# A change to a kernel

A Trainium2 kernel in Tile. Each change is traced through the code before it is run; then its result is given, and at the end why.

## The inputs

From the reference program:

~~~python
kernel_name = 'mk_gps_d1_gnn_r8_cf39e1'
~~~

The reference program's inputs, by name, type and shape:

~~~text
x: float32 [12500, 256]
src: int32 [200000]
dst: int32 [200000]
edge_weight: float32 [200000]
L0_gnn_W: float32 [256, 256]
L0_gnn_b: float32 [256]
L0_mix_Wqkv: float32 [1536, 256]
L0_mix_Wout: float32 [256, 512]
L0_mix_bout: float32 [256]
L0_ffn_gate_w: float32 [256, 8]
L0_ffn_gate_b: float32 [8]
L0_ffn_w1: float32 [8, 256, 1024]
L0_ffn_b1: float32 [8, 1024]
L0_ffn_w2: float32 [8, 1024, 256]
L0_ffn_b2: float32 [8, 256]
~~~

## The kernel

This version passes the check below. Parts that the changes do not touch are left out, as marked.

~~~python
from contextlib import ExitStack
import concourse.bass as bass
import concourse.tile as tile
from concourse import mybir
from concourse.bass import ds
from concourse._compat import with_exitstack
F32 = mybir.dt.float32
F32R = mybir.dt.float32r
BF = mybir.dt.bfloat16
I32 = mybir.dt.int32
AF = mybir.ActivationFunctionType
OP = mybir.AluOpType
AX = mybir.AxisListType
PSUM = bass.MemoryType.PSUM
DRAM = bass.MemoryType.DRAM
Off = bass.IndirectOffsetOnAxis
N, D, NE = 12500, 256, 200000
H, DH = 8, 64
E, F, CAP = 8, 1024, 1954
EPS = 1e-5
B = 125
NB = -(-N // B)
NL = N - (NB - 1) * B
NP = NB * B
R = 128
NT = -(-N // R)
RL = N - (NT - 1) * R
NS = -(-NB // 4) * 4
EB = 125
EC = NE // EB
CT = 16
NCH = EC // CT
RCS = (20, 30, 40, 48)
RC = RCS[-1]
KW = 6
CH = (0, 9, 28, 52, NCH)
TB = (0, 1, 4, 8)
OWN = (15, 16)
SH = 2
LCAP = (max(OWN) + SH) * 128
LROW = LCAP + RC
LRR = -(-NS * LROW // (64 * RC)) * 64 * RC
GP = 6
RW = D + 4
ES = 2048
JR = 256
NOJOB = E * ES
RBR = NOJOB + JR
W = 4
WAVES = ((4, 2), (5, 2), (6, 2), (6, 2), (7, 2), (10, 2), (13, 2), (16, 2), (19, 2), (22, 2))
WEND = 8
HOT = 4096.0
BIG = 1.0e6
FMAX = 3.4028234663852886e38
MAGIC = 12582912.0
@with_exitstack
def gps_layer(ctx: ExitStack, tc: tile.TileContext, x, src, dst, ew, gW, gb, Wqkv, Wout, bout,
              gate_w, gate_b, w1, b1, w2, b2, out):
    nc = tc.nc
    V, S, G, T, SY = nc.vector, nc.scalar, nc.gpsimd, nc.tensor, nc.sync
    ctx.enter_context(tc.manual_schedule())
    cst = ctx.enter_context(tc.tile_pool(name="cst", bufs=1))
    dram = ctx.enter_context(tc.tile_pool(name="dram", bufs=1, space=DRAM))
    xn_d = dram.tile([NT * R, D], F32, name="xn_d")
# ... lines 65 to 73 left out
    G.iota(dif, pattern=[[1, 128]], base=0, channel_multiplier=-1)
    ident = cst.tile([128, 128], F32, name="ident")
    V.tensor_scalar(ident, dif, 0.0, None, op0=OP.is_equal)
    anti = cst.tile([128, 128], F32, name="anti")
    G.iota(dif, pattern=[[1, 128]], base=-127, channel_multiplier=1)
    V.tensor_scalar(anti, dif, 0.0, None, op0=OP.is_equal)
    G.iota(dif, pattern=[[1, 128]], base=0, channel_multiplier=-1)
# ... lines 81 to 83 left out
    V.tensor_scalar(lows, dif, 0.0, None, op0=OP.is_gt)
    V.scalar_tensor_tensor(lows, identb, HOT, lows, op0=OP.mult, op1=OP.add)
    lowi = cst.tile([128, 128], BF, name="lowi")
    V.tensor_scalar(lowi, dif, 0.0, None, op0=OP.is_ge)
    onesb = cst.tile([128, 128], BF, name="onesb")
    V.memset(onesb, 1.0)
    iof = cst.tile([128, 128], F32, name="iof")
    G.iota(iof, pattern=[[1, 128]], base=0, channel_multiplier=0, allow_small_or_imprecise_dtypes=True)
    io4 = cst.tile([128, 128, 4], BF, name="io4")
    V.tensor_copy(io4, iof[:, :, None].to_broadcast([128, 128, 4]))
    ut_i = cst.tile([128, CT, CT + 1], I32, name="ut_i")
    G.iota(ut_i, pattern=[[-1, CT], [1, CT + 1]], base=0, channel_multiplier=0)
    U = cst.tile([128, CT, CT + 1], BF, name="U")
    V.tensor_scalar(U, ut_i, 0.0, None, op0=OP.is_gt)
    brow = cst.tile([2, 2, D], F32, name="brow")
    for k, a in enumerate((gb, bout)):
        SY.dma_start(brow[:, k], bcast(a, 2, D))
# ... lines 101 to 106 left out
    V.tensor_tensor(brow[:, 1], brow[:, 0], bh, op=OP.subtract)
    V.tensor_tensor(brow[:, 0], bh, brow[:, 1], op=OP.subtract)
# ... lines 109 to 115 left out
    def split(hi, lo, v):
        S.activation(hi, v, AF.Copy)
        V.tensor_tensor(lo, v, hi, op=OP.subtract)
    def half(lo, h, l, v):
        if lo:
            V.tensor_tensor(l, v, h, op=OP.subtract)
        else:
            S.activation(h, v, AF.Copy)
    HL = ((0, 0), (0, 1), (1, 0))
    def mul3(p, lhs, rhs, first=True, last=True):
        for i, (h, k) in enumerate(HL):
            for c in range(2):
                T.matmul(p, lhs(h, c), rhs(k, c), start=(first and i == 0 and c == 0), stop=(last and i == 2 and c == 1))
    Mw = cst.tile([128, 2, 2, D], F32R, name="Mw")
    ga = ctx.enter_context(tc.tile_pool(name="ga", bufs=2))
    zr = ga.tile([128, 512], F32, name="zr", bufs=1)
    G.memset(zr, 0.0)
    def zero_fill(v):
        v = v.rearrange("a b -> (a b)").rearrange("(p q) -> p q", p=128)
        per = v.shape[1]
        z = zr if v.dtype == F32 else zr.bitcast(v.dtype)
        w = z.shape[1]
        for q in range(0, per, w):
            n = min(per, q + w) - q
            SY.dma_start(v[:, q:q + n], z[:, :n])
# ... lines 141 to 146 left out
    with tc.tile_pool(name="ep0", bufs=1) as ep0:
# ... lines 148 to 150 left out
        SY.dma_start(si, src.rearrange("(p c) -> p c", p=EB))
        SY.dma_start(di, dst.rearrange("(p c) -> p c", p=EB))
        SY.dma_start(wv, ew.rearrange("(p c) -> p c", p=EB))
# ... lines 154 to 157 left out
        V.tensor_scalar(sb, sf, 1.0 / B, -(B - 1) / (2 * B), op0=OP.mult, op1=OP.add)
        V.tensor_scalar(sb, sb, MAGIC, None, op0=OP.add)
        V.tensor_scalar(sb, sb, MAGIC, None, op0=OP.subtract)
        V.tensor_copy(sbh, sb)
        V.scalar_tensor_tensor(kw[:, 2], sb, -float(B), sf, op0=OP.mult, op1=OP.add)
        V.tensor_scalar(dh, di, 7, None, op0=OP.logical_shift_right)
        V.tensor_copy(kw[:, 0], dh)
        V.tensor_scalar(di, di, 127, None, op0=OP.bitwise_and)
        V.tensor_copy(kw[:, 1], di)
        S.activation(kw[:, 3], wv, AF.Copy)
        G.tensor_tensor(wv, wv, kw[:, 3], op=OP.subtract)
        S.activation(kw[:, 4], wv, AF.Copy)
        G.tensor_tensor(wv, wv, kw[:, 4], op=OP.subtract)
        S.activation(kw[:, 5], wv, AF.Copy)
    for _ in zero_fill(L_d):
# ... lines 173 to 177 left out
    G.iota(odd, pattern=[[1, 1]], base=0, channel_multiplier=1)
    V.tensor_scalar(odd, odd, 1, None, op0=OP.bitwise_and)
    V.tensor_scalar(owned, odd, 128.0 * (OWN[1] - OWN[0]), 128.0 * OWN[0], op0=OP.mult, op1=OP.add)
    lbase = cst.tile([NS, 1], F32, name="lbase")
    G.iota(lbase, pattern=[[1, 1]], base=0, channel_multiplier=KW * LROW, allow_small_or_imprecise_dtypes=True)
# ... lines 183 to 197 left out
    now = dict(P=0.0, E=0.0, V=0.0, A=0.0)
# ... lines 199 to 201 left out
    def sort_one(c):
# ... lines 203 to 205 left out
        V.tensor_tensor(d["O"], io4[:EB, None, :NS].to_broadcast([EB, 4, NS, 4]), wide(sbh[:, cs], NS),
                        op=OP.is_equal)
    def sort_hot(c):
        d = C[c]
        d["pf"] = sps.tile([NS, CT + 1], F32, name="pq")
        for t in range(CT):
            T.matmul(d["pf"], d["O"][:, t // 4, :, t % 4], U[:EB, t, :], start=(t == 0), stop=(t == CT - 1))
        d["oi"] = so.tile([NS, 1], I32, name="oi", bufs=6)
        of = so.tile([NS, 1], F32, name="of")
        V.tensor_scalar(of, cnt[:, 0:1], float(LCAP), float(KW), op0=OP.min, op1=OP.mult)
        V.tensor_add(d["oi"], of, lbase)
    def sort_sum(c):
        d = C[c]
        pf = d.pop("pf")
        d["cc"] = so.tile([NS, CT], BF, name="cc")
        S.activation(d["cc"], pf[:, :CT], AF.Copy)
        d["ck"] = so.tile([NS, 4], F32, name="ck")
        S.activation(d["ck"], pf[:, 4::4], AF.Copy)
    def sort_add(c):
        ck = C[c].pop("ck")
        V.tensor_add(cnt[:, 0:1], cnt[:, 0:1], ck[:, 3:4])
        V.tensor_tensor(cnt[:, 1:5], cnt[:, 1:5], ck, op=OP.max)
        if c + 1 in CH[1:len(TB)]:
            V.tensor_scalar(cnt[:, 0:1], cnt[:, 0:1], 128.0 * TB[CH.index(c + 1)], None, op0=OP.max)
    def sort_count(c, g):
        d = C[c]
        pc = d["pc", g] = sps.tile([EB, 4, NS], F32, name="pc")
        T.matmul(pc, lows[:EB, :EB], d["O"][:, g].rearrange("p s t -> p t s"), start=True, stop=False)
        for t in range(4):
            T.matmul(pc[:, t, :], d["cc"][:, 4 * g + t:4 * g + t + 1].to_broadcast([NS, EB]),
                     identb[:NS, :NS], start=False, stop=(t == 3))
    def by_sum(c, g):
        return c >= CH[1] and g < NA
    def sort_mask(c, g):
        d = C[c]
        if g == 0:
            d["rk"] = so.tile([EB, CT], BF, name="rk")
            if NA < 4 or c < CH[1]:
                d["cb"] = so.tile([EB, 4, NS, 4], BF, name="cb")
        pc = d.pop(("pc", g))
        if not by_sum(c, g):
            S.activation(d["cb"][:, g].rearrange("p s t -> p t s"), pc, AF.Relu, bias=nhot[:EB])
# ... lines 248 to 250 left out
        for t in range(4):
            S.activation(junk, pc[:, t], AF.Relu, bias=nhot[:EB], accum_out=d["ra"][:, 4 * g + t:4 * g + t + 1])
    def sort_fold(c):
        d = C[c]
        a = sum(by_sum(c, g) for g in range(4))
        if a < 4:
            cb = d.pop("cb")
            d["f2"] = so.tile([EB, 4, NS // 2, 4], BF, name="f2")
            V.tensor_tensor(d["f2"][:, a:], cb[:, a:, :NS // 2], cb[:, a:, NS // 2:], op=OP.add)
    def sort_rank(c):
        d = C[c]
        a = sum(by_sum(c, g) for g in range(4))
        if a:
            V.tensor_copy(d["rk"][:, :4 * a], d.pop("ra"))
        if a == 4:
            return
        f2 = d.pop("f2")
        f4 = so.tile([EB, 4, NS // 4, 4], BF, name="f4")
        V.tensor_tensor(f4[:, a:], f2[:, a:, :NS // 4], f2[:, a:, NS // 4:], op=OP.add)
        with nc.allow_low_precision("one term of the sum is not zero"):
            V.tensor_reduce(d["rk"].rearrange("p (g t) -> p g t", t=4)[:, a:], f4[:, a:].rearrange("p g s t -> p g t s"),
                            axis=AX.X, op=OP.add)
    def sort_hit(c):
        d = C[c]
        d["R"] = so.tile([EB, 4, RC, 4], BF, name="R")
        V.tensor_tensor(d["R"], io4[:EB, None, :RC].to_broadcast([EB, 4, RC, 4]), wide(d["rk"], RC), op=OP.is_equal)
# ... lines 277 to 282 left out
    def sort_place(c, g):
# ... lines 284 to 286 left out
        for t in range(4):
            T.matmul(d["pm"][:, :, :RCS[g]], d["O"][:, g, :, t], d["Rm", g][:, :, :, t], start=(g == 0 and t == 0),
                     stop=(g == 3 and t == 3), skip_group_check=True)
    def sort_take(c):
        d = C[c]
        d["ms"] = so.tile([NS, RC, KW], BF, name="ms", bufs=3)
        S.activation(d["ms"].rearrange("p r k -> p k r"), d.pop("pm"), AF.Copy)
    def sort_store(c):
        d = C.pop(c)
        G.indirect_dma_start(out=L_d[:, :], out_offset=Off(ap=d["oi"][:, :1], axis=1),
                             in_=d["ms"].rearrange("p a b -> p (a b)"), in_offset=None)
        now["P"] += 1045
# ... lines 299 to 311 left out
    def sort_gen():
        sort_one(0)
        for i in range(NCH + 3):
            for s, st in enumerate(STEPS):
# ... lines 316 to 320 left out
    with tc.tile_pool(name="zp", bufs=2) as zp:
        xg, mv, rs, xn = {}, {}, {}, {}
        XA = 5
        def ln_load(g):
            nb = min(4, NT - g)
            xg[g] = zp.tile([R, 4, D], F32, name="xg", bufs=XA + 1)
            if g + nb < NT:
                SY.dma_start(xg[g][:, :nb], x[g * R:(g + nb) * R].rearrange("(b p) d -> p b d", p=R))
                return
            V.memset(xg[g][:, nb - 1], 0.0)
            if nb > 1:
                SY.dma_start(xg[g][:, :nb - 1], x[g * R:(NT - 1) * R].rearrange("(b p) d -> p b d", p=R))
            SY.dma_start(xg[g][:RL, nb - 1], x[(NT - 1) * R:])
        def ln_stats(g):
# ... lines 335 to 342 left out
            S.activation(rs[g][:, 0, :nb], mv[g][:, :nb, 1], AF.Sqrt, bias=epsc[:R])
        def ln_norm(g):
            nb = min(4, NT - g)
            r = rs.pop(g)
            V.reciprocal(r[:, 0, :nb], r[:, 0, :nb])
            V.scalar_tensor_tensor(r[:, 1, :nb], mv.pop(g)[:, :nb, 0], -1.0, r[:, 0, :nb], op0=OP.mult, op1=OP.mult)
            xn = zp.tile([R, 4, D], F32, name="xn")
            for b in range(nb):
                S.activation(xn[:, b], xg[g][:, b], AF.Identity, bias=r[:, 1, b:b + 1], scale=r[:, 0, b:b + 1])
            xg.pop(g)
            SY.dma_start(xn_d[g * R:(g + nb) * R].rearrange("(b p) d -> p b d", p=R), xn[:, :nb])
# ... lines 354 to 366 left out
        next(zg)
        for a, v in ((wg, gW.rearrange("(a p) c -> p a c", p=128)), (wo, Wout.rearrange("(a p) c -> p a c", p=128)),
                     (Wq, Wqkv[0:512].rearrange("(a p) c -> p a c", p=128)),
                     (wkv, Wqkv[512:1536].rearrange("(a p) c -> p a c", p=128)),
                     (b1r, b1.rearrange("e (f p) -> (e f) p", p=128)), (b2r, b2)):
            SY.dma_start(a, v)
        sdone0 = lns = 0
        for k, _ in sg:
            sdone0 += 1
            if k == CH[1]:
                break
            while lns < 58 * sdone0 / (8 * CH[1]):
                lns += 1
                next(zg, None)
        for _ in zg:
            pass
    at = wcst.enter_context(tc.tile_pool(name="at", bufs=2, side="right"))
# ... lines 384 to 394 stand in the diff
            if c:
                now[k] = max(now[k], now["P"]) + c
    def fits(cost):
        return all(now[k] <= now["P"] + FT for k, c in zip("EVA", cost) if c)
    class Stream:
        def __init__(self, gen):
            self.gen, self.done, self.ready = gen, False, 0
        def step(self):
            c = next(self.gen, "end")
            if c == "end":
                self.done = True
                return False
            if c is None:
                return False
            spend(c)
            self.ready = max([now[k] for k, v in zip("EVA", c) if v] + [now["P"]])
            return True
    def own(k, u):
        return (TB[k + 1] if k + 1 < len(TB) else OWN[u]) - TB[k]
    def pair_tiles(k):
        return [(u, t) for u in range(2) for t in range(own(k, u))] + [(2, t) for t in range(SH) if k + 1 == len(TB)]
    LE = GP * 2 * max(OWN[u] - TB[-1] for u in range(2))
    def pairs_of(k):
        return min(2 * GP, LE // (2 * max(own(k, u) for u in range(2))))
    def table(k, q, name, dt, *last):
        n = 1
        for a in last:
            n *= a
        t = ga.tile([128, LE * n], dt, name=name)
        tw = max(own(k, u) for u in range(2))
        t = t[:, :pairs_of(k) * 2 * tw * n]
        v = t.rearrange("p (a u t k) -> p a u t k", u=2, t=tw, k=n) if last else t.rearrange("p (a u t) -> p a u t", u=2, t=tw)
        ml[k, name, q] = v
        return v
    def lists(k, q):
        gp = pairs_of(k)
        ng = min(gp, NB // 2 - q * gp)
        mt = table(k, q, "mt", BF, KW)
        for u in range(2):
            tb = own(k, u)
            lv = bass.AP(tensor=L_d.tensor, offset=L_d.offset + ((2 * q * gp + u) * LROW + TB[k] * 128) * KW,
                         ap=[[KW * tb, 128], [2 * KW * LROW, ng], [1, KW * tb]])
            SY.dma_start(mt[:, :ng, u, :tb].rearrange("p a b c -> p a (b c)"), lv)
    def parts(k, q):
        gp = pairs_of(k)
        ng = min(gp, NB // 2 - q * gp)
        mt = ml[k, "mt", q]
        ds_ = table(k, q, "dst", I32)
        sl = table(k, q, "sl", F32)
        wt = table(k, q, "wt", F32)
        views = [(slice(0, 1), own(k, 0)), (slice(1, 2), own(k, 1))]
        if own(k, 0) == own(k, 1):
            views = [(slice(0, 2), own(k, 0))]
        for u, tb in views:
            entry(mt[:, :ng, u, :tb], ds_[:, :ng, u, :tb], sl[:, :ng, u, :tb], wt[:, :ng, u, :tb])
            spend((0, 600, 0))
    def entry(m, row, pos, w):
        V.scalar_tensor_tensor(row, m[..., 0], 128.0, m[..., 1], op0=OP.mult, op1=OP.add)
        V.tensor_tensor(w, m[..., 3], m[..., 4], op=OP.add)
        V.tensor_copy(pos, m[..., 2])
        V.tensor_tensor(w, w, m[..., 5], op=OP.add)
    def shared_lists():
        for u in range(2):
            ml["sm", u] = ga.tile([128, NB // 2, SH, KW], BF, name=f"sm{u}", bufs=1)
            lv = bass.AP(tensor=L_d.tensor, offset=L_d.offset + (u * LROW + OWN[u] * 128) * KW,
                         ap=[[KW * SH, 128], [2 * KW * LROW, NB // 2], [1, KW * SH]])
            SY.dma_start(ml["sm", u].rearrange("p a b c -> p a (b c)"), lv)
    def shared_parts():
        e = []
        for u in range(2):
            e.append(ga.tile([128, NB // 2, SH, 3], F32, name=f"se{u}", bufs=1))
            entry(ml["sm", u], *(e[u][:, :, :, i] for i in range(3)))
        p = aps.tile([128, NB // 2, SH, 3], F32, name="acc", bufs=2)
        T.matmul(p.rearrange("p a b c -> p (a b c)"), anti, e[1].rearrange("p a b c -> p (a b c)"), start=True, stop=True)
        S.activation(e[1], p, AF.Copy)
        ml["sd"] = ga.tile([128, NB // 2, SH], I32, name="sds", bufs=1)
        V.tensor_tensor(ml["sd"], e[0][:, :, :, 0], e[1][:, :, ::-1, 0], op=OP.add)
        V.tensor_tensor(e[0][:, :, :, 1], e[0][:, :, :, 1], e[1][:, :, ::-1, 1], op=OP.add)
        ml["se"] = e
    def tile_of(k, i):
        l = pair_tiles(k)
        p, r = divmod(i, len(l))
# ... lines 477 to 503 stand in the diff
        return pre.setdefault((k, i), bool(TWICE) and k == len(TB) - 1 and i % TWICE[1] < TWICE[0] and not ag.done
                              and tile_of(k, i)[2] < 2)
    def weigh(k, i, lo):
        if not twice(k, i):
            return
# ... lines 509 to 599 stand in the diff
        cent = wp.tile([128, 128], F32, name="cent")
        V.tensor_copy(cent, ident)
        for h in range(2):
            hs = slice(h * 64, h * 64 + 64)
            V.tensor_scalar(cent[hs, hs], cent[hs, hs], -1.0 / DH, None, op0=OP.add)
        for a in range(8):
            p = aps.tile([128, 2, 128], F32, name="kvp")
            for c in range(2):
                T.matmul(p[:, c, :], wkv[:, a, c * 128:(c + 1) * 128], cent, start=True, stop=True)
            split(WkvT[:, 0, :, a * 128:(a + 1) * 128], WkvT[:, 1, :, a * 128:(a + 1) * 128], p)
            yield (440, 400, 400)
        for a in range(2):
            p = aps.tile([128, 2, 128], F32, name="kvp")
            for c in range(2):
                T.transpose(p[:, c, :], wg[:, a, c * 128:(c + 1) * 128], ident)
            split(WgT[:, 0, :, a * 128:(a + 1) * 128], WgT[:, 1, :, a * 128:(a + 1) * 128], p)
            yield (250, 400, 400)
        for a in range(4):
            p = aps.tile([128, 2, 128], F32, name="kvp")
            for c in range(2):
                T.transpose(p[:, c, :], wo[:, c, a * 128:(a + 1) * 128], ident)
            S.activation(WoT[:, a, :], p.rearrange("p a b -> p (a b)"), AF.Copy)
            yield (250, 0, 400)
        pb = aps.tile([128, 2, 128], F32, name="kvp")
        T.transpose(pb[:, 0, :64], b1r, ident[:64, :64])
        b1t = wp.tile([128, E, F // 128], F32, name="b1t")
        S.activation(b1t.rearrange("p a b -> p (a b)"), pb[:, 0, :64], AF.Copy)
        SY.dma_start(b1_d.rearrange("e p f -> p e f"), b1t)
        b2h = wp.tile([E, 2, D], F32R, name="b2h")
        split(b2h[:, 0], b2h[:, 1], b2r)
        SY.dma_start(b2_d, b2h.bitcast(F32))
        yield (150, 300, 500)
        dots = aps.tile([128, 4, 128], F32, name="dots")
        xa, xt, sq, kv, ss = {}, {}, {}, {}, {}
        def load(b):
            xa[b] = at.tile([R, D], F32, name="xa", bufs=4)
            SY.dma_start(xa[b], xn_d[b * R:(b + 1) * R])
        def wide():
            return "x" in px
        def turn(b):
            p = px[b] = px["x"].tile([128, 2, R], F32, name="py" if b % 2 else "pl") if wide() else aps.tile(
                [128, 2, R], F32, name="kvp")
            a = xa.pop(b)
            for c in range(2):
                T.transpose(p[:, c, :], a[:, c * 128:(c + 1) * 128], ident)
        def high(b):
            xt[b] = at.tile([128, 2, 2, R], F32R, name="axt", bufs=3)
            S.activation(xt[b][:, 0], px[b], AF.Copy)
        def low(b):
            V.tensor_tensor(xt[b][:, 1], px.pop(b), xt[b][:, 0], op=OP.subtract)
            SY.dma_start(xt_d[b], xt[b].rearrange("p h a r -> p (h a r)").bitcast(F32))
        pk = {}
        def project(b, u):
            p = pk[b, u] = (px["x"] if u and wide() else aps).tile([R, 512], F32, name="kvp")
            mul3(p, lambda h, c: xt[b][:, h, c, :], lambda h, c: WkvT[:, h, c, u * 512:(u + 1) * 512])
            if u:
                del xt[b]
        def read(b, u):
            p = pk.pop((b, u))
            if u == 0:
                kv[b] = at.tile([R, 2, 512], F32, name="kv", bufs=3)
                sq[b] = at.tile([R, 16, DH], F32, name="sq")
            S.activation(sq[b][:, u * 8:u * 8 + 8, :].rearrange("p a b -> p (a b)"), p, AF.Square)
            S.activation(kv[b][:, u], p, AF.Copy)
        def var(b):
            ss[b] = at.tile([R, 16], F32, name="ss")
            V.tensor_reduce(ss[b], sq.pop(b), axis=AX.X, op=OP.add)
            V.tensor_scalar(ss[b], ss[b], 1.0 / DH, EPS, op0=OP.mult, op1=OP.add)
            V.tensor_tensor(ss[b][:, :8], ss[b][:, :8], ss[b][:, 8:], op=OP.mult)
        def root(b):
            S.activation(ss[b][:, :8], ss[b][:, :8], AF.Sqrt)
        def scale(b):
            s = ss.pop(b)
# ... lines 673 to 675 left out
        def dot(b):
            k = kv.pop(b)
            for h in range(4):
                hs = slice(h * 128, h * 128 + 128)
                T.matmul(dots[:, h, :], k[:, 0, hs], k[:, 1, hs], start=(b == 0 and h == 0),
                         stop=(b == NT - 1 and h == 3), skip_group_check=True)
# ... lines 682 to 685 left out
        for i in range(-2, NT + 2):
# ... lines 687 to 692 left out
            if is_tile(i - 2):
                scale(i - 2)
# ... lines 695 to 739 left out
        db = at.tile([128, 4, 128], F32, name="sq")
        V.memset(db, 0.0)
        for u in range(2):
            us = slice(u * 64, u * 64 + 64)
            S.activation(db[us, :, us], dots[us, :, us], AF.Copy, scale=1.0 / N)
        Tt = at.tile([128, 4, D], F32, name="kv", bufs=3)
        yield (0, 0, 0)
        for h in range(4):
            p = aps.tile([128, D], F32, name="kvp")
            T.matmul(p, db[:, h, :], Wq[:, h, :], start=True, stop=True)
            S.activation(Tt[:, h, :], p, AF.Copy)
            yield (440, 0, 0)
        for c in range(2):
            p = aps.tile([128, D], F32, name="kvp")
            for h in range(4):
                T.matmul(p, Tt[:, h, c * 128:(c + 1) * 128], WoT[:, h, :], start=(h == 0), stop=(h == 3))
            split(Mw[:, 0, c, :], Mw[:, 1, c, :], p)
            yield (1750, 300, 300)
    ag = Stream(attn_gen())
# ... lines 759 to 778 stand in the diff
    ov = so.tile([NS, 5], F32, name="ov")
    for h in range(4):
        V.tensor_scalar(ov[:, h:h + 1], cnt[:, 1 + h:2 + h], float(RCS[h]), 128.0 * SH + 1, op0=OP.is_gt, op1=OP.mult)
    V.tensor_tensor(ov[:, 4:5], cnt[:, 0:1], owned, op=OP.subtract)
    V.tensor_scalar(ov[:, 4:5], ov[:, 4:5], 0.0, None, op0=OP.max)
    po = sps.tile([5, NS], F32, name="pq")
    T.matmul(po, ov, ident[:NS, :NS], start=True, stop=True)
    ps = so.tile([5, NS // 2], F32, name="ps")
    V.tensor_reduce(ps, po.rearrange("p (a b) -> p a b", b=2), axis=AX.X, op=OP.add)
    o1 = so.tile([5, 1], F32, name="o1")
    V.tensor_reduce(o1, ps, axis=AX.X, op=OP.max)
    po2 = sps.tile([1, 5], F32, name="pq")
    T.matmul(po2, o1, ident[:5, :5], start=True, stop=True)
    o2 = so.tile([1, 1], F32, name="o2")
    V.tensor_reduce(o2, po2, axis=AX.X, op=OP.max)
    bad = cst.tile([1, 1], I32, name="bad")
# ... lines 795 to 797 left out
    with tc.If(badv > 0):
        with tc.tile_pool(name="fb", bufs=1) as fb, tc.tile_pool(name="fbp", bufs=1, space=PSUM) as fbp:
            for v in (L_d, h_d):
                for _ in zero_fill(v):
                    pass
            with tc.For_i(0, EC) as i:
# ... lines 804 to 806 left out
                for t, a in ((s_i, src), (d_i, dst), (w_i, ew)):
                    SY.dma_start(t, a.rearrange("(c p) -> c p", p=EB)[ds(i, 1), :].rearrange("c p -> p c"))
                m = fb.tile([EB, D], F32, name="m")
                G.indirect_dma_start(out=m, out_offset=None, in_=xn_d[:, :], in_offset=Off(ap=d_i[:, :1], axis=0))
# ... lines 811 to 814 left out
                T.matmul(pe, s_f.to_broadcast([EB, EB]), ident[:EB, :EB], start=True, stop=True)
                eq = fb.tile([EB, EB], F32, name="eq")
                V.tensor_scalar(eq, pe, s_f, None, op0=OP.is_equal)
                pq = fbp.tile([EB, D], F32, name="pq")
                T.matmul(pq, eq, m, start=True, stop=True)
# ... lines 820 to 823 left out
                V.tensor_reduce(du, low, axis=AX.X, op=OP.add)
# ... lines 825 to 828 left out
                G.indirect_dma_start(out=cur, out_offset=None, in_=h_d[:, :], in_offset=Off(ap=s_i[:, :1], axis=0))
                V.tensor_add(cur, cur, pq)
                G.indirect_dma_start(out=h_d[:, :], out_offset=Off(ap=w_x[:, :1], axis=0), in_=cur, in_offset=None,
                                     bounds_check=N - 1, oob_is_err=False)
    rp = ctx.enter_context(tc.tile_pool(name="rp", bufs=2))
# ... lines 834 to 836 left out
    SY.dma_start(gwt, gate_w.rearrange("(a p) e -> p a e", p=128))
    gbt = rp.tile([128, E], F32, name="gbt", bufs=1)
    SY.dma_start(gbt, bcast(gate_b, 128, E))
    rev = rp.tile([128, E], F32, name="rev", bufs=1)
    V.tensor_scalar(rev, iof[:, :E], -1.0, float(E), op0=OP.mult, op1=OP.add)
    lim = rp.tile([128, E], F32, name="lim", bufs=1)
    V.tensor_scalar(lim, iof[:, :E], float(ES), float(CAP), op0=OP.mult, op1=OP.add)
    base = rp.tile([128, E], F32, name="base", bufs=1)
    V.tensor_scalar(base, iof[:, :E], float(ES), -1.0, op0=OP.mult, op1=OP.add)
    tok = rp.tile([128, 1], F32, name="tok", bufs=1)
    G.iota(tok, pattern=[[1, 1]], base=1, channel_multiplier=1, allow_small_or_imprecise_dtypes=True)
    there = rp.tile([128, 1], F32, name="there", bufs=1)
    V.tensor_scalar(there, tok, float(RL), None, op0=OP.is_le)
    RG = 4
    NG = -(-NT // RG)
    A = {}
# ... lines 853 to 862 left out
    def load_rows(i, k):
        v = h_d if k == "h" else x
        e = A[k, i] = rp.tile([R, 2, D], F32, name=k)
        if 2 * i + 2 < NT:
            SY.dma_start(e, v[2 * i * R:(2 * i + 2) * R].rearrange("(b p) d -> p b d", p=R))
            return
        V.memset(e[:, 1], 0.0)
        SY.dma_start(e[:, 0], v[2 * i * R:(2 * i + 1) * R])
        SY.dma_start(e[:RL, 1], v[(2 * i + 1) * R:N])
    def load_turned(i):
        A["xt", i] = rp.tile([128, 2, 2, 2, R], F32R, name="xt")
        SY.dma_start(A["xt", i].rearrange("p b h a r -> p b (h a r)").bitcast(F32),
                     xt_d[2 * i:2 * i + 2].rearrange("b p f -> p b f"))
    def turn_h(i):
        h = A.pop(("h", i))
        p = A["ph", i] = cps.tile([128, 2, 2, R], F32, name="pl")
        for b in range(2):
            for c in range(2):
                T.transpose(p[:, b, c, :], h[:, b, c * 128:(c + 1) * 128], ident)
# ... lines 882 to 885 left out
    def mix(i, b):
        if b == 0:
            A["py", i] = cps.tile([R, 2, D], F32, name="py")
        py = A["py", i]
# ... lines 890 to 892 left out
        T.matmul(py[:, b], ones2[:, :R], bhl, start=False, stop=True)
    def stat(i):
# ... lines 895 to 898 left out
        V.tensor_tensor(row[:, j:j + 2, :D], A.pop(("py", i)), A.pop(("e", i)), op=OP.add)
# ... lines 900 to 904 left out
        if j + 2 == nr(q):
            n = nr(q)
            A["rs", q] = rp.tile([R, RG], F32, name="rrs")
            S.activation(A["rs", q][:, :n], row[:, :n, D + 1], AF.Sqrt, bias=epsc[:R])
    def keep_rows(q):
        row, n = A["row", q], nr(q)
        if q == NG - 1:
            n -= 1
            SY.dma_start(out[(NT - 1) * R:], row[:RL, n, :D])
        SY.dma_start(out[q * RG * R:(q * RG + n) * R].rearrange("(b p) d -> p b d", p=R), row[:, :n, :D])
    def norm(q):
        rs, row = A.pop(("rs", q)), A["row", q]
# ... lines 917 to 919 left out
        for j in range(n):
            V.tensor_scalar(nrm[:, j], row[:, j, :D], row[:, j, D:D + 1], row[:, j, D + 1:D + 2],
                            op0=OP.subtract, op1=OP.mult)
    def turn(i):
        q, j = i // 2, i % 2 * 2
        p = A["pt", i] = aps.tile([128, 2, 2, R], F32, name="dots")
        for b in range(2):
            for c in range(2):
                T.transpose(p[:, b, c, :], A["nrm", q][:, j + b, c * 128:(c + 1) * 128], ident)
    def turned(i):
        A["lt", i] = rp.tile([128, 2, 2, R], F32, name="lt", bufs=1)
        S.activation(A["lt", i], A.pop(("pt", i)), AF.Copy)
    def logit(i):
        pl = A["pl", i] = aps.tile([R, 2, E], F32, name="dots")
        lt = A.pop(("lt", i))
        for b in range(2):
            for c in range(2):
                T.matmul(pl[:, b], lt[:, b, c, :], gwt[:, c, :], start=(c == 0), stop=(c == 1))
    def bias(i):
# ... lines 939 to 943 left out
        V.tensor_tensor(A["lg", q][:, j:j + 2], A.pop(("pl", i)), bce(gbt)[:, :2], op=OP.add)
    def soft(q):
        lg = A["lg", q]
        mx = rp.tile([R, RG], F32, name="mx")
        V.tensor_reduce(mx, lg, axis=AX.X, op=OP.max)
        V.tensor_tensor(lg, lg, bc(mx), op=OP.subtract)
        S.activation(lg, lg, AF.Exp)
    def pick(q):
        lg, row = A.pop(("lg", q)), A["row", q]
# ... lines 953 to 955 left out
        V.tensor_reduce(sm, lg, axis=AX.X, op=OP.add)
        V.reciprocal(sm, sm)
        V.tensor_tensor(lg, lg, bc(sm), op=OP.mult)
        V.tensor_reduce(pr, lg, axis=AX.X, op=OP.max)
        V.tensor_tensor(t3, lg, bc(pr), op=OP.is_equal)
        V.tensor_tensor(t3, t3, bce(rev), op=OP.mult)
        V.tensor_reduce(sm, t3, axis=AX.X, op=OP.max)
        oh = A["oh", q] = rp.tile([R, RG, E], F32, name="oh", bufs=3)
        V.tensor_tensor(oh, bce(rev), bc(sm), op=OP.is_equal)
# ... lines 965 to 972 left out
    def place(q):
        ohb = A.pop(("ohb", q))
        pp = A["pp", q] = aps.tile([R, RG + 1, E], F32, name="dots")
        T.matmul(pp, lowi[:R, :R], ohb[:, RG:], start=True, stop=False)
        for d in range(1, RG + 1):
            T.matmul(pp, onesb[:R, :R], ohb[:, RG - d:2 * RG + 1 - d], start=False, stop=(d == RG))
    def slot(q):
        pp, oh, row = A.pop(("pp", q)), A.pop(("oh", q)), A["row", q]
# ... lines 981 to 985 left out
        V.tensor_tensor(t3, t3, oh, op=OP.mult)
        V.tensor_reduce(s, t3, axis=AX.X, op=OP.add)
        V.tensor_tensor(t3, oh, bce(lim), op=OP.mult)
        V.tensor_reduce(e_, t3, axis=AX.X, op=OP.add)
        V.tensor_tensor(e_, s, e_, op=OP.is_ge)
        si = A["si", q] = rp.tile([R, RG], I32, name="rsi", bufs=3)
        V.scalar_tensor_tensor(si, e_, BIG, s, op0=OP.mult, op1=OP.add)
# ... lines 993 to 996 left out
    def send(q, j):
        if not (0 <= q < NG and j < nr(q)):
            return
        G.indirect_dma_start(out=rb_d[:, :], out_offset=Off(ap=A["si", q][:, j:j + 1], axis=0),
                             in_=A["row", q][:, j], in_offset=None, bounds_check=NOJOB - 1, oob_is_err=False)
        now["P"] += 1045
        if j == nr(q) - 1:
            del A["si", q], A["row", q]
            sent[0] = q + 1
            when[q] = now["P"]
# ... lines 1007 to 1009 left out
    def row_gen():
        def ready(i):
            return kept[0] * B >= min(N, 2 * (i + 1) * R) or kept[0] == NB
        asked = {}
        def ask(i):
            if i < npair and i not in asked and ready(i):
                load_rows(i, "h")
                asked[i] = now["P"]
# ... lines 1018 to 1023 left out
        for i in range(npair):
            while not ask(i):
                yield None
            while now["P"] < asked[i] + 5000:
# ... lines 1028 to 1041 left out
            while q >= 4 and not (q - 4 in when and when[q - 4] + LAG <= now["P"]):
# ... lines 1043 to 1045 left out
            if i % 2 or i == npair - 1:
                while q > fed[0] + 1:
# ... lines 1048 to 1054 left out
    def route_gen():
        for q in range(NG):
            while normed[0] <= q:
# ... lines 1058 to 1077 left out
            due[0] = max(due[0], now["P"] + (4000 if kept[0] < NB else 1500))
    done = rp.tile([1, E], F32, name="done", bufs=1)
    V.memset(done, 0.0)
    incl = rp.tile([1, E, E], F32, name="incl", bufs=1)
    V.tensor_tensor(incl, iof[:1, :E, None].to_broadcast([1, E, E]), iof[:1, None, :E].to_broadcast([1, E, E]),
                    op=OP.is_ge)
    est = rp.tile([1, E], F32, name="est", bufs=1)
    V.tensor_scalar(est, iof[:1, :E], float(ES), -1.0, op0=OP.mult, op1=OP.add)
    def todo(counts, last):
        av, fl = rp.tile([1, E], F32, name="av"), rp.tile([1, E], F32, name="fl")
        V.tensor_tensor(av, counts, est, op=OP.subtract)
# ... lines 1089 to 1094 left out
        V.tensor_scalar(av, av, MAGIC, None, op0=OP.add)
        V.scalar_tensor_tensor(av, av, MAGIC, done, op0=OP.subtract, op1=OP.subtract)
        return av
    def choose(counts, n, last):
# ... lines 1099 to 1105 left out
        V.tensor_reduce(pr, x3, axis=AX.X, op=OP.add)
        jj = iof[:1, :W]
        V.tensor_tensor(cm, pr[:, None, :].to_broadcast([1, W, E]), jj[:, :, None].to_broadcast([1, W, E]), op=OP.is_le)
        V.tensor_reduce(ej, cm, axis=AX.X, op=OP.add)
        V.tensor_tensor(w3, cm, pr[:, None, :].to_broadcast([1, W, E]), op=OP.mult)
        V.tensor_reduce(tj, w3, axis=AX.X, op=OP.max)
        V.tensor_tensor(w3, ej[:, :, None].to_broadcast([1, W, E]), iof[:1, None, :E].to_broadcast([1, W, E]), op=OP.is_equal)
        V.tensor_tensor(w3, w3, done[:, None, :].to_broadcast([1, W, E]), op=OP.mult)
        V.tensor_reduce(dj, w3, axis=AX.X, op=OP.add)
        V.tensor_tensor(dj, dj, tj, op=OP.subtract)
        V.tensor_tensor(dj, dj, jj, op=OP.add)
        job = rp.tile([1, 2, W], I32, name="job", bufs=3)
        V.tensor_scalar(tj, ej, float(ES), None, op0=OP.mult)
        V.scalar_tensor_tensor(tj, dj, float(JR), tj, op0=OP.mult, op1=OP.add)
        V.tensor_scalar(job[:, 0], tj, float(NOJOB), None, op0=OP.min)
        V.tensor_scalar(job[:, 1], ej, float(E - 1), None, op0=OP.min)
        V.tensor_tensor(pr, pr, av, op=OP.subtract)
        V.tensor_scalar(pr, pr, -1.0, float(n), op0=OP.mult, op1=OP.add)
        V.tensor_scalar(pr, pr, 0.0, None, op0=OP.max)
        V.tensor_tensor(pr, pr, av, op=OP.min)
        V.tensor_tensor(done, done, pr, op=OP.add)
# ... lines 1127 to 1130 left out
    def job_load(n, job, k):
# ... lines 1132 to 1135 left out
        SY.dma_start(rt, rb_d[ds(rv, JR)].rearrange("(a p) c -> p a c", p=128))
        b1t = xp.tile([128, 8], F32, name="b1t", bufs=3)
        SY.dma_start(b1t, b1_d[ds(ev, 1)].rearrange("e p f -> p (e f)"))
        b2t = xp.tile([2, D], F32R, name="b2t", bufs=3)
        SY.dma_start(b2t.bitcast(F32), b2_d[ds(ev, 1)].rearrange("e h d -> (e h) d"))
        JB[n] = dict(rt=rt, ev=ev, b1=b1t, b2=b2t)
    def w_load(n, k, p):
        j = JB[n]
        t = j["ws", k, p] = fx["pool"].tile([128, 2, 256], F32, name="ws", bufs=7)
        if k == 1:
            SY.dma_start(t, w1[ds(j["ev"], 1), :, p * 256:p * 256 + 256].rearrange("e (a p) f -> p (e a) f", p=128))
        else:
            SY.dma_start(t, w2[ds(j["ev"], 1), p * 256:p * 256 + 256].rearrange("e (a p) d -> p (e a) d", p=128))
# ... lines 1149 to 1153 left out
    def job_norm(n):
# ... lines 1155 to 1157 left out
        for i in range(2):
            V.tensor_scalar(nrm[:, i], rt[:, i, :D], rt[:, i, D:D + 1], rt[:, i, D + 1:D + 2],
                            op0=OP.subtract, op1=OP.mult)
    def job_turn(n):
# ... lines 1162 to 1164 left out
        for i in range(2):
            for c in range(2):
                T.transpose(p[:, c, i, :], j["nrm"][:, i, c * 128:(c + 1) * 128], ident)
# ... lines 1168 to 1170 left out
    def job_up(n, p):
# ... lines 1172 to 1174 left out
        j["ph", p] = ph = (cps if p % 2 else aps).tile([128, 2, JR], F32, name="kvp")
# ... lines 1176 to 1178 left out
    def h_part(n, p, lo):
        j = JB[n]
        fs = slice(2 * p, 2 * p + 2)
        if not lo:
            hf = j["hf", p] = fx["pool"].tile([128, 2, JR], F32, name="hf", bufs=3)
            for u in range(2):
                S.activation(hf[:, u], j["ph", p][:, u], AF.Relu, bias=j["b1"][:, 2 * p + u:2 * p + u + 1])
        half(lo, j["h"][:, 0, fs], j["h"][:, 1, fs], j["hf", p])
    def job_down(n, p):
        j = JB[n]
        if p == 0:
            j["py"] = cps.tile([128, 2, D], F32, name="jy")
        for i in range(2):
            if p == 0:
                T.matmul(j["py"][:, i], ones2, j["b2"], start=(i == 0), stop=False, skip_group_check=True)
            for f in (2 * p, 2 * p + 1):
                for h, w in HL:
                    T.matmul(j["py"][:, i], j["h"][:, h, f, i * 128:i * 128 + 128], j["wh", 2, p][:, w, f - 2 * p, :], start=False,
                             stop=(p == 3 and i == 1 and f == 7 and (h, w) == HL[-1]), skip_group_check=True)
    def y_part(n):
        j = JB[n]
        j["y"] = fx["pool"].tile([128, 2, D], F32, name="y", bufs=1)
        for i in range(2):
            S.activation(j["y"][:, i], j["py"][:, i], AF.Copy, scale=j["rt"][:, i, D + 2:D + 3])
    def job_out(n, i, eng):
# ... lines 1204 to 1206 left out
        if i == 0:
# ... lines 1208 to 1214 left out
            V.tensor_scalar(ti, rt[:, :, D + 3], 0.0, BIG, op0=OP.is_equal, op1=OP.mult)
# ... lines 1216 to 1219 left out
        V.tensor_scalar(fin, y, 0.0, 0.0, op0=OP.mult, op1=OP.is_equal)
        V.copy_predicated(u, fin, y)
        V.tensor_tensor(u, u, rt[:, :, :D], op=OP.add)
    def job_put(n, i):
        j = JB[n]
        G.indirect_dma_start(out=out, out_offset=Off(ap=j["tj"][:, i:i + 1], axis=0), in_=j["u"][:, i], in_offset=None,
                             bounds_check=N - 1, oob_is_err=False)
        now["P"] += 1045
        if i:
            del JB[n]
    def jobs(n0, n1, load, alone):
        def helped(n):
            return is_job(n) and alone <= n < n1 - 1
        def is_job(n):
            return n0 <= n < n1
        def w_parts(t):
            n, s = divmod(t, 8)
            l = []
            if s >= 4:
                l.append((n + 1, 1, s - 4))
            if s >= 5:
                l.append((n + 1, 2, s - 5))
            if s == 0:
                l.append((n, 2, 3))
            return [w for w in l if is_job(w[0])]
        while not load(n0):
            yield None
        yield (0, 0, 0)
        for t in range(8 * n0 - 12, 8 * n1 + 5):
            n, s = divmod(t, 8)
# ... lines 1250 to 1258 left out
            m, r = divmod(t - 2, 8)
# ... lines 1260 to 1264 left out
            if s == 1 and is_job(m):
                job_out(m, 0, G if helped(m) else V)
# ... lines 1267 to 1273 left out
            m, r = divmod(t - 1, 8)
# ... lines 1275 to 1284 left out
            for m, k, p in w_parts(t + 3):
                while not load(m):
# ... lines 1287 to 1290 left out
    for _, n in WAVES:
        first.append(first[-1] + n)
# ... lines 1293 to 1312 left out
    streams = [Stream(f()) for f in (row_gen, route_gen, job_gen)]
    def work(limit):
        n = 0
        while n < limit and fits((1, 1, 1)):
            n += 1
            if not ag.done:
                if ag.ready > now["P"] + SA:
                    return
                ag.step()
                continue
            if "pool" not in fx:
                if not gh:
                    wcst.close()
                    fx["stack"] = ctx.enter_context(ExitStack())
                    fx["pool"] = fx["stack"].enter_context(tc.tile_pool(name="xp", bufs=2, side="right"))
                continue
# ... lines 1329 to 1342 stand in the diff
        work(4)
    av = todo(base[:1], True)
    nl = rp.tile([1, 1], F32, name="nl")
    V.tensor_reduce(nl, av, axis=AX.X, op=OP.add)
    V.tensor_scalar(nl, nl, 1.0 / W, (W - 1) / (2.0 * W), op0=OP.mult, op1=OP.add)
    V.tensor_scalar(nl, nl, MAGIC, None, op0=OP.add)
    nw = rp.tile([1, 1], I32, name="nw")
    V.tensor_scalar(nw, nl, MAGIC, None, op0=OP.subtract)
    nv = nc.values_load(nw[0:1, 0:1], min_val=0, max_val=E * (CAP // JR + 1) // W)
    with tc.For_i(0, nv):
        wave = choose(base[:1], W, True)
        def load(n):
            if n not in JB:
                job_load(n, wave, n)
            return True
        for _ in jobs(0, W, load, 0):
# ... lines 1359 to 1361 left out
def kernel(**inputs):
# ... lines 1363 to 1367 left out
    for name in _INS:
        a = np.ascontiguousarray(inputs[name])
        arrays[f"in_{name}_dram"] = a
        args.append(nc.dram_tensor(f"in_{name}_dram", a.shape, mybir.dt.from_np(a.dtype), kind="ExternalInput").ap())
    args.append(nc.dram_tensor("out_0_dram", (N, D), F32, kind="ExternalOutput").ap())
# ... lines 1373 to 1376 left out
~~~

## The check

Each version is built for the chip and then run in the instruction-level simulator with its race detector on. The run must end, and the outputs must be finite and agree with the reference within bounds. A version can fail by a data race, a semaphore race, a deadlock, NaN or inf, wrong values, a read of memory that it has not written, or a refusal by the build. The simulator fills memory that was never written with NaN and refuses most reads of bytes that still belong to an earlier tile. Tile gives a tile its slot at its first write; tiles of one tag take their slots in the order in which the code first writes them, while other ready work may be reordered; a deadlock over slots is found when the kernel is built.

## Change 1, to the kernel above

~~~diff
--- before.py
+++ after.py
@@ -384,11 +384,12 @@
     aps = ctx.enter_context(tc.tile_pool(name="aps", bufs=1, space=PSUM))
     ml, gt, gh, sel, acc, old = {}, {}, {}, {}, {}, {}
     pre = {}
-    REP, SL, FT = 1, 500, 2500
+    SL, SR, SJ, FT = 500, 500, 2500, 2500
     SA, SB = 2500, 700
     TWICE = (1, 2)
     HI, LO = 4, 3
     LEAD = 10
+    EARLY = 30
     KT = 4
     def spend(cost):
         for k, c in zip("EVA", cost):
@@ -477,27 +478,27 @@
         return (*divmod(p, pairs_of(k)), *l[r])
     def fetch(k, i):
         q, j, u, t = tile_of(k, i)
-        gt[i] = ga.tile([128, D], F32, name="g", bufs=LEAD + 2)
+        gt[k, i] = ga.tile([128, D], F32, name="g", bufs=LEAD + 2)
         ix = ml[k, "dst", q][:, j, u, t:t + 1] if u < 2 else ml["sd"][:, q * pairs_of(k) + j, t:t + 1]
-        G.indirect_dma_start(out=gt[i], out_offset=None, in_=xn_d[:, :], in_offset=Off(ap=ix, axis=0))
+        G.indirect_dma_start(out=gt[k, i], out_offset=None, in_=xn_d[:, :], in_offset=Off(ap=ix, axis=0))
         now["P"] = max(now["P"], now["E"] - 8000, now["V"] - 8000) + 1045
     def select(k, i):
         q, j, u, t = tile_of(k, i)
         if u == 2:
             p = q * pairs_of(k) + j
             for v in range(2):
-                sel[i, v] = ga.tile([128, B], F32, name="s1", bufs=16)
-                V.tensor_scalar(sel[i, v], iof[:, :B], ml["se"][0][:, p, t, 1:2],
+                sel[k, i, v] = ga.tile([128, B], F32, name="s1", bufs=16)
+                V.tensor_scalar(sel[k, i, v], iof[:, :B], ml["se"][0][:, p, t, 1:2],
                                 ml["se"][v][:, p, SH - 1 - t if v else t, 2:3], op0=OP.is_equal, op1=OP.mult)
             spend((0, 500, 0))
             return
         sl = ml[k, "sl", q][:, j, u, t:t + 1]
         if twice(k, i):
-            sel[i] = ga.tile([128, B], F32R, name="s1", bufs=16)
-            V.tensor_scalar(sel[i], iof[:, :B], sl, None, op0=OP.is_equal)
+            sel[k, i] = ga.tile([128, B], F32R, name="s1", bufs=16)
+            V.tensor_scalar(sel[k, i], iof[:, :B], sl, None, op0=OP.is_equal)
         else:
-            sel[i] = ga.tile([128, B], F32, name="s1", bufs=16)
-            V.tensor_scalar(sel[i], iof[:, :B], sl, ml[k, "wt", q][:, j, u, t:t + 1],
+            sel[k, i] = ga.tile([128, B], F32, name="s1", bufs=16)
+            V.tensor_scalar(sel[k, i], iof[:, :B], sl, ml[k, "wt", q][:, j, u, t:t + 1],
                             op0=OP.is_equal, op1=OP.mult)
         spend((0, 250, 0))
     def twice(k, i):
@@ -509,91 +510,88 @@
         q, j, u, t = tile_of(k, i)
         w = ml[k, "wt", q][:, j, u, t:t + 1]
         if not lo:
-            gh[i] = at.tile([128, 2, D], F32R, name="gh", bufs=6)
-            S.activation(gh[i][:, 0], gt[i], AF.Copy, scale=w)
+            gh[k, i] = at.tile([128, 2, D], F32R, name="gh", bufs=6)
+            S.activation(gh[k, i][:, 0], gt[k, i], AF.Copy, scale=w)
             spend((0, 0, 380))
         else:
-            V.scalar_tensor_tensor(gh[i][:, 1], gt.pop(i), w, gh[i][:, 0], op0=OP.mult, op1=OP.subtract)
+            V.scalar_tensor_tensor(gh[k, i][:, 1], gt.pop((k, i)), w, gh[k, i][:, 0], op0=OP.mult, op1=OP.subtract)
             spend((0, 340, 0))
     def rows_of(v, p):
         n = min(2, NB - 2 * p)
         return v[2 * p * B:(2 * p + n) * B].rearrange("(b r) d -> r b d", r=B), n
     def load_old(k, p):
         if k and 2 * p < NB:
-            old[p] = ga.tile([B, 2, D], F32, name="old")
+            old[k, p] = ga.tile([B, 2, D], F32, name="old")
             v, n = rows_of(h_d, p)
-            SY.dma_start(old[p][:, :n], v)
+            SY.dma_start(old[k, p][:, :n], v)
     def keep(k, p):
         v, n = rows_of(h_d, p)
         e = ga.tile([B, 2, D], F32, name="new")
-        a = acc.pop(p)
+        a = acc.pop((k, p))
         if k:
-            V.tensor_tensor(e[:, :n], a[:, :n], old.pop(p)[:, :n], op=OP.add)
+            V.tensor_tensor(e[:, :n], a[:, :n], old.pop((k, p))[:, :n], op=OP.add)
             spend((0, 600, 0))
         else:
             S.activation(e[:, :n], a[:, :n], AF.Copy)
             spend((0, 0, 550))
         SY.dma_start(v, e[:, :n])
-    def gather(k, beside):
-        pt = pair_tiles(k)
-        n = len(pt)
-        nt = NB // 2 * n
-        gp = pairs_of(k)
-        per = gp * n
-        lists(k, 0)
-        parts(k, 0)
-        load_old(k, 0)
-        if k + 1 == len(TB):
-            shared_lists()
-        for i in range(LEAD):
-            fetch(k, i)
-        for i in range(5):
-            select(k, i)
-        for i in range(HI):
-            weigh(k, i, False)
-        for i in range(LO):
-            weigh(k, i, True)
-        if k + 1 == len(TB):
-            shared_parts()
-        for i in range(nt):
-            q, r = divmod(i, per)
-            if (q + 1) * gp < NB // 2:
-                if r == per - LEAD - 14:
-                    lists(k, q + 1)
-                if r == per - LEAD - 2:
-                    parts(k, q + 1)
-            if i + LEAD < nt:
-                fetch(k, i + LEAD)
-            if i + 5 < nt:
-                select(k, i + 5)
+    def gather(ks, beside):
+        seq = [(k, i) for k in ks for i in range(NB // 2 * len(pair_tiles(k)))]
+        nt = len(seq)
+        at_tile = {}
+        g = 0
+        for k in ks:
+            n = len(pair_tiles(k)) * pairs_of(k)
+            for q in range(-(-NB // 2 // pairs_of(k))):
+                at_tile.setdefault(max(0, g - LEAD - 14), []).append((lists, k, q))
+                at_tile.setdefault(max(0, g - LEAD - 2), []).append((parts, k, q))
+                g += n
+            g = sum(a <= k for a, _ in seq)
+        def ahead(g):
+            for f, *a in at_tile.pop(g, ()):
+                f(*a)
+            for n, f, *a in ((LEAD, fetch), (5, select), (HI, weigh, False), (LO, weigh, True)):
+                for h in range(g + n if g else 0, g + n + 1):
+                    if h < nt:
+                        f(*seq[h], *a)
+        load_old(ks[0], 0)
+        for g, (k, i) in enumerate(seq):
+            if g == 0 and k + 1 == len(TB):
+                shared_lists()
+            ahead(g)
+            if g == 0 and k + 1 == len(TB):
+                shared_parts()
+            pt = pair_tiles(k)
+            n = len(pt)
             p, t = divmod(i, n)
-            if t == min(n - 2, KT) + 1:
-                load_old(k, p + 1)
             if t == 0:
-                acc[p] = aps.tile([B, 2, D], F32, name="acc", bufs=2)
-            if i + HI < nt:
-                weigh(k, i + HI, False)
-            if i + LO < nt:
-                weigh(k, i + LO, True)
+                acc[k, p] = aps.tile([B, 2, D], F32, name="acc", bufs=2)
             u = pt[t][0]
+            a = acc[k, p]
             if twice(k, i):
                 for v in range(2):
-                    T.matmul(acc[p][:, u], sel[i], gh[i][:, v], start=(t == 0 and v == 0), stop=(t == n - 1 and v == 1),
+                    T.matmul(a[:, u], sel[k, i], gh[k, i][:, v], start=(t == 0 and v == 0), stop=(t == n - 1 and v == 1),
                              skip_group_check=True)
-                del sel[i], gh[i]
+                del sel[k, i], gh[k, i]
                 spend((220, 0, 0))
             elif u == 2:
                 for v in range(2):
-                    T.matmul(acc[p][:, v], sel.pop((i, v)), gt[i], start=False, stop=(t == n - 1 and v == 1),
+                    T.matmul(a[:, v], sel.pop((k, i, v)), gt[k, i], start=False, stop=(t == n - 1 and v == 1),
                              skip_group_check=True)
-                del gt[i]
+                del gt[k, i]
                 spend((860, 0, 0))
             else:
-                T.matmul(acc[p][:, u], sel.pop(i), gt.pop(i), start=(t == 0), stop=(t == n - 1), skip_group_check=True)
+                T.matmul(a[:, u], sel.pop((k, i)), gt.pop((k, i)), start=(t == 0), stop=(t == n - 1), skip_group_check=True)
                 spend((430, 0, 0))
-            if t == min(n - 2, KT) and p:
-                keep(k, p - 1)
-            beside(i, nt)
+            if t == min(n - 2, KT):
+                e = (k, p - 1) if p else (k - 1, NB // 2 - 1)
+                if e in acc:
+                    keep(*e)
+            if t == min(n - 2, KT) + 1:
+                e = (k, p + 1) if p + 1 < NB // 2 else (k + 1, 0)
+                if e[0] in ks:
+                    load_old(*e)
+            beside(k, i, g, nt)
         keep(k, NB // 2 - 1)
     px = {}
     def attn_gen():
@@ -759,20 +757,22 @@
     zrg = zero_fill(rb_d)
     for a in now:
         now[a] = 0.0
-    left = [8 * (CH[k + 1] + 2) + 5 for k in range(len(TB))]
     sdone = [sdone0]
-    def beside_sort(k, i, n):
-        if i % 3 == 0:
+    goal = [(0, sdone0)]
+    for k in range(len(TB) - 1):
+        goal.append((goal[-1][0] + NB // 2 * len(pair_tiles(k)), 8 * (CH[k + 2] + 2) + 5))
+    goal = [(max(0, g - EARLY), n) for g, n in goal]
+    def beside_sort(k, i, g, n):
+        if g % 3 == 0:
             next(zrg, None)
-        w0, w1 = left[k], left[k + 1]
-        while sdone[0] < w0 + (w1 - w0) * (i + 1) / n:
+        (g0, n0), (g1, n1) = next(((a, b) for a, b in zip(goal, goal[1:]) if g < b[0]), (goal[-1], goal[-1]))
+        while sdone[0] < (n0 + (n1 - n0) * (g + 1 - g0) / (g1 - g0) if g1 > g0 else n1):
             sdone[0] += 1
             spend(next(sg, (0, (0, 0, 0)))[1])
         while not ag.done and ag.ready <= now["P"] + SB and fits((1, 1, 1)):
             if not ag.step():
                 break
-    for k in range(len(TB) - 1):
-        gather(k, lambda i, n: beside_sort(k, i, n))
+    gather(range(len(TB) - 1), beside_sort)
     for g in (sg, zrg):
         for _ in g:
             pass
@@ -1329,14 +1329,14 @@
             if sends and now["P"] >= due[0]:
                 send(*sends.pop(0))
                 due[0] = now["P"] + (3000 if kept[0] < NB else 0)
-            for g in streams * REP:
-                if not g.done and g.ready <= now["P"] + SL and fits((1, 1, 1)):
+            for g, slack in zip(streams, (SL, SR, SJ)):
+                if not g.done and g.ready <= now["P"] + slack and fits((1, 1, 1)):
                     g.step()
             return
-    def beside_second(i, n):
+    def beside_second(k, i, g, n):
         kept[0] = max(0, (i - KT) // len(pair_tiles(len(TB) - 1)) * 2)
         work(4)
-    gather(len(TB) - 1, beside_second)
+    gather((len(TB) - 1,), beside_second)
     kept[0] = NB
     while sends or not all(g.done for g in streams):
         now["P"] += 1045
~~~

### Trace

1. The hunks, in order.
 - Constants: `REP` goes, `SR, SJ` and `EARLY = 30` arrive. Host-side pacing only.
 - `fetch`, `select`, `weigh`, `load_old`, `keep`: the dict keys `i`, `p` become `(k, i)`, `(k, p)`. Tags "g" (12 slots), "s1" (16), "gh" (6), "old", "new" and "acc" (2 PSUM slots) keep their sizes.
 - `gather(ks, beside)`: several passes become one sequence. `at_tile` decides when `lists` (tag "mt") and `parts` (tags "dst", "sl", "wt") run; prefetch now crosses pass boundaries.
 - `beside_sort` and `goal`: sort progress is set by global tile number; passes 0 to 2 share one `gather`.
 - `work` and `beside_second`: a slack per stream, and a new signature.

2. The keys. Could a key be written one way and read another? `gt[k, i]` is popped with `gt.pop((k, i))` or deleted with `del gt[k, i]`; `sel[k, i, v]` is popped as `(k, i, v)`; `acc.pop((k, p))` and `old.pop((k, p))` match their writers. `work` only tests whether `gh` is empty, and both writers and `del` use the same key. Closed.

3. Sizes of the passes. NB = 100, so there are 50 pairs. LE = 6·2·(16−8) = 96.
 - Pass 0: `own` is 1 and 1, 2 tiles a pair, `pairs_of` = min(12, 48) = 12. Groups are 24 tiles, starting at 0, 24, 48, 72, 96; the last holds 2 pairs, or 4 tiles. Total 100.
 - Pass 1: `own` 3, 6 tiles a pair, 12 pairs, groups of 72 at 100, 172, 244, 316, 388 (the last is 12 tiles). Ends at 400.
 - Pass 2: `own` 4, 8 tiles a pair, groups of 96 at 400 to 784. Ends at 800.
 - The loop count `-(-NB // 2 // pairs_of(k))` is −(−50 // 12) = 5, and `g = sum(a <= k ...)` resets g to 100, 400, 800. The starts are right.

4. Does a list get read before the sort has stored its part? Goals are (0, sdone0), (70, 8·(28+2)+5), (370, 8·(52+2)+5), (770, 8·(NCH+2)+5), the same thresholds as the removed `left`. At g = 69 the target is the full n1. `lists(1, 0)` runs at 100−24 = 76, inside `ahead(76)`, after `beside` of 75. The stores of that part are therefore issued first, and L_d is a tile whose write and read are ordered. Passes 2 and 3 likewise. Closed.

5. `acc`, `old` and h_d over a boundary. Pass 0 has min(n−2, KT) = 0: at t = 0 of pair p, acc (0, p) is made and written, then (0, p−1) is kept. `(1, 0)` is made at g = 100 with (0, 49) still live, so two of two. At t = 4 of (1, 0), `e = (0, 49)` is in `acc` and is kept; (1, 1) is made later, at t = 0. `load_old(1, 0)` comes at tile 99 and reads rows of pair 0, kept at tile 2. At most two "old" live. Closed.

6. Table slots. Tags "mt", "dst", "sl", "wt" come from `ga`, which has `bufs=2`, and `table` passes no `bufs`. First writes happen in code order, so for "sl": (0,0) slot 0, (0,1) slot 1, (0,2) slot 0, (0,3) slot 1, (0,4) slot 0, (1,0) slot 1. Does each taker find the previous holder's last reader already issued?
 - "mt": `lists(1,0)` at 76 takes the slot of (0,3), read only by `parts(0,3)` at 72−12 = 60. Fine.
 - `parts(0,4)` at 96−12 = 84 takes the slot of (0,2), tiles 48 to 71. All are selected by g = 66. Fine.
 - `parts(1,0)` at 100−12 = 88 takes the slot of (0,3), tiles 72 to 95.

7. That last case by hand. `ahead(88)` first runs `at_tile.pop(88)`, which is `parts(1, 0)`, and only then the prefetch lines.
 - "dst": tile 95 was fetched at g = 85. Free.
 - "sl" and "wt": `select` runs at distance 5. At g = 87 it did tile 92. Tiles 93, 94 and 95 belong to group 3 of pass 0, (p, r) with p = 46, 47 and q = 3. Their selects come at g = 88 (after `parts`), 89 and 90.
 - `select` reads `sl = ml[k, "sl", q][:, j, u, t:t + 1]` and `ml[k, "wt", q]`, which are exactly those tiles. So the old "sl" and "wt" have three VectorE readers still to come when `entry` writes the new ones.

8. Does anything separate them? The release of an old tile depends on all its accessors. `entry` for (1,0) writes `w` and `pos` on VectorE, and needs that release; the release needs `V.tensor_scalar(sel[k, i], ..., sl, ...)` for 93 to 95, also VectorE, behind it in code order. The kernel enters `tc.manual_schedule()`, whose name says the code order stands. The Trainium skill's PSUM page gives the VectorE queue as strict FIFO, so an in-order queue makes `entry` wait for instructions behind it. A reordering scheduler could issue those three selects first, since their s1 slots and inputs are ready. The printed lines favour kept order.

9. The same test elsewhere. Pass 1 to 2: `parts(2,0)` at 388 takes the slot of (1,3), tiles 316 to 387; by g = 387 tile 392 is selected. Fine, because the last group has 12 tiles rather than 4. Inside a pass, `parts(q+1)` takes the slot of q−1, finished long before. The old code started each pass after the previous one had ended, so it never met the 4-tile group followed by a new pass.

10. Pass 3 alone: `ks = (3,)`, `at_tile[0]` runs lists then parts before any fetch. The first 11 fetches have u < 2, so `ml["sd"]` is not needed before `shared_parts`. The first `u == 2` tile is t = 15, whose fetch is at g = 5. Closed.

11. Weighing. Sort thresholds, keys, `acc` and `old` close. What remains is the "sl"/"wt" slot at g = 88: a first write waiting for three later reads on its own engine. It does not depend on data, and under kept order it is a cycle over slots that is found at the build. The forecast is a deadlock; the residual doubt is whether the three selects may be moved ahead.

Verdict before the run: it deadlocks (chance of passing: 14 in 100).

### Result

The version deadlocked.

~~~text
DeadlockException: Deadlock detected!
Tile wt_4731 (needed by I-4733, InstTensorTensor from kernel.py::454) is waiting for a slot of tag 'wt' (without tag= or offset=, a tile's tag is its name) of pool 'ga' (bufs=2); all of that tag's slots are held by wt_4018, wt_4635.
Tile kvp_4799 (needed by I-4800, InstMatmult from kernel.py::606) is waiting for a slot of tag 'kvp' (without tag= or offset=, a tile's tag is its name) of pool 'aps' (bufs=1); all of that tag's slots are held by kvp_4762.
Tile g_4854 (needed by I-4857, InstDMACopy from kernel.py::483) is waiting for a slot of tag 'g' (without tag= or offset=, a tile's tag is its name) of pool 'ga' (bufs=12); all of that tag's slots are held by g_4597, g_4621, g_4640, g_4666, g_4682, g_4698, g_4736, g_4755, g_4767, g_4784, g_4804, g_4820.
If the tiles on a line above must be live at the same time, raise bufs= for their tag or give some of them another tag.
  line 1373, in kernel: with tile.TileContext(nc) as tc:
~~~

## Trying a fix

Step 7 found it: wt_4731 is the "wt" of `parts(1, 0)` at tile 88. Counting parts calls, wt_4018 is group (0, 3), whose tiles 93 to 95 await `select`; wt_4635 is (0, 4). Equal groups, `NB // 10` pairs each, free that slot earlier without more memory.

~~~diff
--- before.py
+++ after.py
@@ -417,5 +417,5 @@
     LE = GP * 2 * max(OWN[u] - TB[-1] for u in range(2))
     def pairs_of(k):
-        return min(2 * GP, LE // (2 * max(own(k, u) for u in range(2))))
+        return min(NB // 10, LE // (2 * max(own(k, u) for u in range(2))))
     def table(k, q, name, dt, *last):
         n = 1
~~~

Passes 0 to 2 now have five groups of 10 pairs. Group (0, 3) covers tiles 60 to 79, all selected by g = 74, before `parts(1, 0)` at 88; the later boundaries gain room too. Pass 3 keeps 6 pairs. Ten pairs fit the tables, and the sort goals and prefetch distances stay. The remaining risk is a second fault, in the left-out sort or attention lines, that the deadlock hid. Chance of passing: 83 in 100.

The patched version passed the check.

The pass confirms that equal groups release the "wt" and "sl" slots in time, and the check found no second fault behind the deadlock; the patched version was not run on a chip. The patch cures the fault and adds no order. It gives up nothing of the merged sequence: passes 0 to 2 keep five groups each, now of 10 pairs. Pass 3 still ends in a short group of 2 pairs, harmless while no pass follows it.

## Why change 1 failed

The deciding rule, from the code and the result: a slot frees only after its last reader, and where `tc.manual_schedule()` keeps the code order, a first write placed before such a reader of every one of its tag's slots, on the same engine, waits for ever. Before the change each pass had its own `gather`, so every `select` of one pass stood before the next pass's first `parts`, and the short last group did no harm.

On a chip. The build stops while the instructions are being ordered, so no program exists and nothing reaches a chip.

The trace in hindsight. The forecast was right. Steps 6 and 7 decided it, and both hold: the slot of group 3 passes to `parts(1, 0)` while three selects are still behind. Step 8 left open whether the three selects could be moved ahead, resting on the name `manual_schedule()`; the result settles that they were not.

To carry over. When passes over a ring of table slots are merged into one sequence, check at each boundary that the first write to a new group's tables comes after the last reader of the group whose slot it takes (here, with two slots, the group two before it). A short last group is the place to look: here `parts` runs 12 tiles ahead and `select` 5, so a last group of 7 tiles would do and one of 4 does not.
